# A change to a kernel

A Trainium2 kernel in raw Bass. Each change is traced through the code before it is run; then its result is given, and at the end why.

## The inputs

From the reference program:

~~~python
kernel_name = 'mk_flamingo_gated_d2_seqx_r8_4b49d9'
~~~

The reference program's inputs, by name, type and shape:

~~~text
x: float32 [8, 128, 128]
ctx_1024: float32 [8, 128, 128]
g_xattn: float32 [2]
g_ffn: float32 [2]
L0_xattn_wq: float32 [128, 128]
L0_xattn_bq: float32 [128]
L0_xattn_wk: float32 [128, 128]
L0_xattn_bk: float32 [128]
L0_xattn_wv: float32 [128, 128]
L0_xattn_bv: float32 [128]
L0_xattn_wo: float32 [128, 128]
L0_xattn_bo: float32 [128]
L0_ffn_Wg: float32 [16, 128]
L0_ffn_W1: float32 [16, 128, 128]
L0_ffn_b1: float32 [16, 128]
L0_ffn_W2: float32 [16, 128, 128]
L0_ffn_b2: float32 [16, 128]
L0_ffn_W3: float32 [16, 128, 128]
L0_ffn_b3: float32 [16, 128]
L1_xattn_Wq: float32 [128, 128]
L1_xattn_bq: float32 [128]
L1_xattn_Wk: float32 [128, 128]
L1_xattn_bk: float32 [128]
L1_xattn_Wv: float32 [128, 128]
L1_xattn_bv: float32 [128]
L1_ffn_weight: float32 [128, 128]
L1_ffn_aux_weight1: float32 [128, 128]
L1_ffn_aux_weight2: float32 [128, 128]
L1_ffn_bias: float32 [128]
~~~

## The kernel

This version passes the check below. Parts that the changes do not touch are left out, as marked.

~~~python
import numpy as np
import concourse.bass as bass
from concourse import mybir
from contextlib import ExitStack
F32 = mybir.dt.float32
F32R = mybir.dt.float32r
BF16 = mybir.dt.bfloat16
F16 = mybir.dt.float16
U32 = mybir.dt.uint32
ALU = mybir.AluOpType
ACT = mybir.ActivationFunctionType
AX = mybir.AxisListType.X
P = 128
D = 128
B = 8
HALVES = 2
HB = B // HALVES
HT = HB * P
T = B * P
H = 16
HD = D // H
# ... lines 22 to 30 left out
(W_V, W_O, W_Q1, W_K1, W_F, W_A1, W_A2, W_G, W_LOW) = (0, 256, 384, 512, 640, 768, 896, 1024, 1024 + E)
# ... lines 32 to 34 left out
MAX_ROW = HD * len(Q_PARTS)
TWO_ONES = 0x3F803F80
GROUPS = 4
GH = H // GROUPS
# ... lines 39 to 41 left out
VC = 3 * HD + 1
RING = 4
SETS = (range(0, HB), range(HB, HB + 2), range(HB + 2, B))
# ... lines 45 to 52 left out
def flamingo(nc, x, ctx_t, w_a, w_b, rows, gates, b2, w_big, b_cols, out):
    scale0 = float(HD) ** -0.5
    scale1 = float(D) ** -0.5
    web_dram = nc.dram_tensor("web_dram", [E, T], F32, kind="Internal").ap()
    stack = ExitStack()
    with stack:
        def sb(name, shape, dt=F32):
            return stack.enter_context(nc.sbuf_tensor(name, shape, dt))
        def sem(name):
            return stack.enter_context(nc.semaphore(name))
        def set_seqs(k):
            return slice(SETS[k].start, SETS[k].stop)
        def set_tok(k):
            return slice(SETS[k].start * P, SETS[k].stop * P)
        def set_cols(k):
            return slice(0, len(SETS[k]) * P)
        def norm_range(norm, k):
            return seqs_range(k) if norm <= 2 else SETS[k]
        def flat(ap):
            return ap.rearrange("p b t -> p (b t)")
        x0 = sb("x0", [P, B, D])
        x1 = sb("x1", [P, B, D])
        x2 = x0
        x3 = x1
        xn = sb("xn", [P, B, D])
        xn_t = sb("xn_t", [P, T])
        xh = sb("xh", [P, T], F32R)
        xl = sb("xl", [P, T], F32R)
# ... lines 81 to 87 stand in the diff
        b2_twice = sb("b2_twice", [E, D])
        wh = sb("wh", [P, E, 3 * D], F32R)
        wl = sb("wl", [P, E, 3 * D], F32R)
        bcol = sb("bcol", [P, E, 3])
        stats = sb("stats", [P, B, 6])
        mv = sb("mv", [P, B, 2])
        var_eps = sb("var_eps", [P, B])
        rstd = sb("rstd", [P, B])
        minus_half = sb("minus_half", [P, B])
        identb = sb("identb", [P, P], BF16)
        rest = x1[:, :, :].rearrange("p b d -> p (b d)").rearrange("p (s t) -> p s t", s=2)
# ... lines 99 to 105 stand in the diff
        negm_rows = sb("negm_rows", [2 * H, 2, P], BF16)
        o_sum = sb("o_sum", [P, 2, D])
        o_nat = sb("o_nat", [P, 2, D])
        o_t = sb("o_t", [P, 2, P])
        den = sb("den", [P, 2, H])
        wf = sb("wf", [P, 2, D])
        raw = sb("raw", [P, B, E])
# ... lines 113 to 122 left out
        wt_t = sb("wt_t", [E, T])
        with ExitStack() as first:
# ... lines 125 to 127 left out
            pe_free = flat(pe[:, :, :]).bitcast(BF16)
            parts = [once(f"parts{n}", [P, 3, HT], BF16) for n in range(2)]
            parts += [pe_free[:, n * 3 * HT:(n + 1) * 3 * HT].rearrange("p (s t) -> p s t", s=3) for n in range(2)]
            p1 = once("p1", [P, RING, GH * P], F16)
            p2 = once("p2", [P, RING, GH * P], F16)
        hh = sb("hh", [P, HRING, HT], F32R)
        hl = sb("hl", [P, HRING, HT], F32R)
        qs_free = qs[:, :, :].rearrange("p h t -> p (h t)").bitcast(F32)
# ... lines 136 to 143 stand in the diff
        den1 = sb("den1", [P, 2, B])
        ps = stack.enter_context(nc.psum_tensor("ps", [P, 8, 512], F32))
        ident = wa[:, A_ID:A_ID + P]
        x_in, ctx_in = ([sem(f"{n}_in{h}") for h in range(HALVES)] for n in ("x", "ctx"))
        wa_in, wb_in, row_in, gate_in, b2_in, bcol_in = (
            sem(n) for n in ("wa_in", "wb_in", "row_in", "gate_in", "b2_in", "bcol_in"))
        rows_in = [sem(f"rows_in{n}") for n in range(4)]
        negm_in = [sem(f"negm_in{n}") for n in range(2)]
        web_in = [sem(f"web_in{n}") for n in range(WEB)]
        raw_in = [sem(f"raw_in{n}") for n in range(len(CHUNKS))]
        wt_out = sem("wt_out")
        out_done = sem("out_done")
        vec = sem("vec")
        vec_u = sem("vec_u")
        pads, pools_ready = sem("pads"), sem("pools_ready")
        var_ready, rstd_ready, xn_ready, xn_tr, xn_t_ready = (
            sem(n) for n in ("var_ready", "rstd_ready", "xn_ready", "xn_tr", "xn_t_ready"))
        proj_ready, part1, rest_ready, part2, part3 = (
# ... lines 162 to 169 stand in the diff
        st_ready, exp_done, p2_pool, p2_vec, av_done = (
            sem(n) for n in ("st_ready", "exp_done", "p2_pool", "p2_vec", "av_done"))
        o_done, o_proj, x1_done = (sem(n) for n in ("o_done", "o_proj", "x1_done"))
        x_split, gate_mm, gate_evac, gate_exp, wts_ready, wts_tr, wt_evac, b2_ready, b2_mm, low_done = (
            sem(n) for n in ("x_split", "gate_mm", "gate_evac", "gate_exp", "wts_ready", "wts_tr", "wt_evac",
                             "b2_ready", "b2_mm", "low_done"))
        a_ready, c_ready, act_t, h0_done, mult_done, hi_done, w2_done = (
# ... lines 177 to 185 stand in the diff
        def tok(b):
            return slice(b * P, (b + 1) * P)
        def half(h):
            return slice(h * HT, (h + 1) * HT)
        def seqs(h):
            return slice(h * HB, (h + 1) * HB)
        def seqs_range(h):
            return range(h * HB, (h + 1) * HB)
# ... lines 194 to 212 left out
        def stage_bank(stage, k):
            n = ("experts", "norm 3", "queries", "scores", "probabilities", "values", "norm 4", "last").index(stage)
            return (6, 0, 2)[k] + n % 2
        def norm_bank(norm, h):
            return 4 + h if norm == 1 else (0, 6)[h] if norm == 2 else stage_bank(f"norm {norm}", h)
# ... lines 218 to 221 left out
        block = stack.enter_context(nc.Block())
        @block.sync
        def _(sp):
            x_t = x.rearrange("b t d -> t b d")
            sp.dma_start(x0[:, seqs(0), :], x_t[:, seqs(0), :]).then_inc(x_in[0], 16)
            sp.dma_start(wa[:, :], w_a).then_inc(wa_in, 16)
            sp.dma_start(x0[:, seqs(1), :], x_t[:, seqs(1), :]).then_inc(x_in[1], 16)
# ... lines 229 to 235 stand in the diff
                sp.wait_ge(pads, n + 1)
                for part, ready in enumerate((part1, part2, part3)):
                    sp.wait_ge(ready, n + 1)
                    for r, term in enumerate(terms):
                        if term == part:
                            sp.dma_start(dst[r * HD:(r + 1) * HD, :, half(n // 2)],
                                         parts[n][:, part, :]).then_inc(rows_in[n], 16)
            sp.dma_start(b2_sb[:, :], b2).then_inc(b2_in, 16)
            sp.dma_start(bcol[:, :, 1:3], b_cols).then_inc(bcol_in, 16)
            def bring_weights(c):
                lo, hi = CHUNKS[c]
                dst = w_first if c == 0 else w_rest[:, lo - EARLY:hi - EARLY, :]
                sp.dma_start(dst, w_big[:, lo:hi, :]).then_inc(raw_in[c], 16)
            sp.wait_ge(v_proj, 4)
            sp.wait_ge(k1_proj, 2)
            bring_weights(0)
            for b in range(B):
                sp.wait_ge(t_evac, t_before_negm(b) + 1)
                sp.dma_start(qs[MAX_ROW:MAX_ROW + 2, :, tok(b)], negm_rows[:, b % 2, :]).then_inc(negm_in[b % 2], 16)
            def store_weights(h):
                sp.wait_ge(wt_evac, h + 1)
                sp.dma_start(web_dram[:, half(h)], wt_t[:, half(h)]).then_inc(wt_out, 16)
                sp.wait_ge(wt_out, 16 * (h + 1))
            def spread(u, e, s, h):
                wait(sp, mult_done, u - (WEB - 1))
                sp.dma_start(web[:, s, :], web_dram[bass.ds(e, 1), half(h)].partition_broadcast(P))\
                    .then_inc(web_in[s], 16)
            sp.wait_ge(st_ready, NG)
# ... lines 264 to 269 left out
            with sp.Fori(WEB, E - WEB + 1, WEB) as e:
# ... lines 271 to 273 left out
            with sp.Fori(0, E - WEB + 1, WEB) as e:
# ... lines 275 to 277 left out
            for k in range(len(SETS)):
                sp.wait_ge(x4_done, k + 1)
                sp.dma_start(out_t[:, set_seqs(k), :], x4[:, set_seqs(k), :]).then_inc(out_done, 16)
            sp.wait_ge(out_done, 16 * len(SETS))
        @block.gpsimd
        def _(pool):
            def root(norm, k):
                bs = norm_range(norm, k)
                pool.wait_ge(var_ready, norm_count(norm, k))
# ... lines 287 to 294 stand in the diff
            pool.memset(ks[:, :, HT:T].bitcast(U32), TWO_ONES).then_inc(pads, 1)
            pool.memset(qs[:, :, HT:T].bitcast(U32), 0).then_inc(pads, 1)
# ... lines 297 to 303 stand in the diff
                pool.tensor_tensor(v_parts[:, hv, 0:HD], vf, v_parts[:, hv, HD:2 * HD], ALU.subtract).then_inc(v_done, 1)
            def split13(e):
                pool.wait_ge(w_hi, e + 1)
                pool.tensor_tensor(wl[:, bass.ds(e, 1), 0:2 * D], w_of(e)[:, :, 0:2 * D],
                                   wh[:, bass.ds(e, 1), 0:2 * D].bitcast(F32), ALU.subtract).then_inc(w13_lo, 1)
            for j in range(NG):
# ... lines 310 to 318 left out
            def weight(u, s, w):
# ... lines 320 to 323 left out
                pool.tensor_tensor(hw[:, w, :], h0[:, s, :], web[:, w, :], ALU.mult).then_inc(mult_done, 1)
# ... lines 325 to 333 left out
                weight(u, u % 2, u % WEB)
                if u == 1:
                    root(2, 1)
                if u == E + 5:
                    root(3, 0)
            for norm, k in NORMS[NORMS.index((4, 0)):]:
# ... lines 340 to 345 stand in the diff
                act.wait_ge(proj_ready, n + 1)
                act.activation(parts[n][:, 0, :], ps[:, n, :], ACT.Identity, bias=wa[:, col:col + 1]).then_inc(part1, 1)
            def second_part(n):
                act.wait_ge(rest_ready, n + 1)
                act.activation(parts[n][:, 1, :], rest[:, n % 2, :], ACT.Copy).then_inc(part2, 1)
            for h in range(HALVES):
                first_part(2 * h)
                act.wait_ge(xn_tr, h + 1)
                act.activation(xn_t[:, half(h)], ps[:, 4 + h, :], ACT.Copy).then_inc(xn_t_ready, 1)
                second_part(2 * h)
                first_part(2 * h + 1)
                second_part(2 * h + 1)
# ... lines 358 to 378 stand in the diff
            act.activation(b2_twice[:, :], b2_sb[:, :], ACT.Copy, scale=2.0).then_inc(b2_ready, 1)
            def norm_out(norm, k):
                bs = norm_range(norm, k)
                columns, src = slice(bs.start * P, bs.stop * P), ps[:, norm_bank(norm, k), 0:len(bs) * P]
                act.wait_ge(xn_tr, norm_count(norm, k))
                if norm == 2:
                    act.activation(xh[:, columns], src, ACT.Copy)
                act.activation(xn_t[:, columns], src, ACT.Copy).then_inc(xn_t_ready, 1)
            def gate_exponential(h):
                act.wait_ge(gate_evac, h + 1)
                act.activation(sg[:, seqs(h), :], raw[:, seqs(h), :], ACT.Exp, scale=-1.0).then_inc(gate_exp, 1)
            def high_w(e):
                if isinstance(e, int):
                    act.wait_ge(raw_in[[e < hi for lo, hi in CHUNKS].index(True)], 16)
                act.activation(wh[:, bass.ds(e, 1), :], w_of(e), ACT.Copy).then_inc(w_hi, 1)
            def high_h(u):
# ... lines 395 to 397 left out
                act.activation(hh[:, w, :], hw[:, w, :], ACT.Copy).then_inc(hi_done, 1)
            def first_product(u, e, s):
                act.wait_ge(a_ready, u + 1)
                wait(act, h0_done, u - 1)
                act.activation(a1[:, s, :], ps[:, s, :], ACT.Identity,
                               bias=bcol[:, bass.ds(e, 1), 1:2].rearrange("p e o -> p (e o)"))
# ... lines 404 to 409 stand in the diff
                    gate_exponential(0)
                if step in (STEP_EXP - 6, STEP_EXP - 4):
                    high_w(0 if step == STEP_EXP - 6 else 1)
                j = step - ST_LAG
                if j == 0:
                    act.wait_ge(rows_in[2], 16 * len(K_PARTS))
                    act.wait_ge(rows_in[3], 16 * len(Q_PARTS))
                if 0 <= j < NG:
                    act.wait_ge(st_ready, j + 1)
                    wait_p2(act, j - RING)
                    act.activation(pe[:, j % RING, :], ps[:, 2 + j % 2, :], ACT.Exp, scale=scale0)
                    wait(act, av_done, j - RING + 1)
                    act.activation(p1[:, j % RING, :], ps[:, 2 + j % 2, :], ACT.Exp, scale=scale0).then_inc(exp_done, 1)
                if step % GROUPS == 1:
                    b = step // GROUPS - 1
                    if 0 <= b < B:
# ... lines 426 to 428 left out
                        act.activation(negm_rows[:, b % 2, :], ps[0:2 * H, 6, 0:P // 2].bitcast(BF16),
                                       ACT.Copy).then_inc(t_evac, 1)
                    b = step // GROUPS - 4
                    if 0 <= b < B:
                        act.wait_ge(t_ready, t_before_o(b) + 1)
                        wait(act, o_proj, b - 1)
                        act.activation(o_t[:, b % 2, :], ps[:, 6, 0:P], ACT.Copy).then_inc(t_evac, 1)
# ... lines 436 to 439 left out
            def y_out(k):
                h, first = divmod(SETS[k].start, HB)
                act.wait_ge(w2_done, E * (h + 1))
                act.activation(y_t[:, set_tok(k)], ps[:, 4 + h, first * P:(first + len(SETS[k])) * P],
                               ACT.Copy).then_inc(y_evac, 1)
            def queries(k):
                act.wait_ge(q1_mm, k + 1)
                act.activation(q1_t[:, set_tok(k)], ps[:, stage_bank("queries", k), set_cols(k)], ACT.Identity,
                               bias=wa[:, A_COL + 2:A_COL + 3]).then_inc(q1_evac, 1)
            def exponentials(k):
                act.wait_ge(negm1_done, k + 1)
                for i, b in enumerate(SETS[k]):
                    e = act.activation(pr[:, b, :], ps[:, stage_bank("scores", k), tok(i)], ACT.Exp, scale=scale1,
# ... lines 453 to 460 stand in the diff
                if u >= 3:
                    high_h(u - 3)
                first_product(u, u % E, u % 2)
                if u == 4:
                    norm_out(2, 1)
                if u == 7:
# ... lines 467 to 477 left out
            late = (1, 2)
            for k in late:
                y_out(k)
            norm_out(4, 0)
            for k in late:
                norm_out(3, k)
            for k in late:
                queries(k)
            last_tanh(0)
            for k in late:
                exponentials(k)
            for k in late:
                norm_out(4, k)
            for k in late:
                last_tanh(k)
        @block.tensor
        def _(pe_):
# ... lines 495 to 497 left out
            def gate_scores(h):
                pe_.wait_ge(xn_t_ready, norm_count(2, h))
                for i in range(HB):
                    m = pe_.matmul(ps[:, gate_bank(h), i * E:(i + 1) * E], xn_t[:, tok(h * HB + i)],
                                   wb[:, W_G:W_G + E], start=True, stop=True)
                m.then_inc(gate_mm, 1)
            def turn_weights(h):
                pe_.wait_ge(wts_ready, h + 1)
                pe_.wait_ge(low_done, h + 1)
                for i in range(HB):
                    t = pe_.transpose(ps[0:E, wts_bank(h), tok(i)], wts[:, h * HB + i, :], ident)
                t.then_inc(wts_tr, 1)
            def turn_sequences(bs, bank):
                for i, b in enumerate(bs):
                    t = pe_.transpose(ps[:, bank, tok(i)], xn[:, b, :], ident)
                t.then_inc(xn_tr, 1)
            pe_.wait_ge(wa_in, 16)
            for h in range(HALVES):
                pe_.wait_ge(ctx_in[h], 16)
                pe_.matmul(ps[:, 2 * h, :], wa[:, A_WK:A_WK + D], ctx_sb[:, half(h)], start=True,
                           stop=True).then_inc(proj_ready, 1)
                pe_.wait_ge(xn_ready, h + 1)
                turn_sequences(seqs_range(h), 4 + h)
# ... lines 521 to 541 stand in the diff
                for bank, col, freed, ready in ((u % 2, 0, act_t, a_ready), (2 + u % 2, D, h0_done, c_ready)):
                    wait(pe_, freed, u - 1)
                    cols = slice(col, col + D)
                    pe_.matmul(ps[:, bank, :], wh[:, e, cols], xh[:, half(h)], start=True, stop=False)
                    pe_.matmul(ps[:, bank, :], wh[:, e, cols], xl[:, half(h)], start=False, stop=False)
# ... lines 547 to 552 stand in the diff
                if step == STEP_N2 + 3:
                    gate_scores(0)
                if step == STEP_N2 + 8:
                    turn_weights(0)
                j = step
                if j < NG:
                    b, g = divmod(j, GROUPS)
                    if j % (GROUPS * HB) == 0:
                        for n in (0, 1):
                            pe_.wait_ge(rows_in[2 * (b // HB) + n], 16 * len(Q_PARTS))
# ... lines 563 to 565 left out
                    for i in range(GH):
                        m = pe_.matmul(ps[:, j % 2, tok(i)], qs[:, g * GH + i, tok(b)], ks[:, g * GH + i, tok(b)],
# ... lines 568 to 572 left out
                if 0 <= j < NG:
# ... lines 574 to 577 left out
                    for i in range(GH):
                        m = pe_.matmul(ps[:, 2 + j % 2, tok(i)], ks[:, g * GH + i, tok(b)], qs[:, g * GH + i, tok(b)],
# ... lines 580 to 582 left out
                if 0 <= j < NG:
                    b, g = divmod(j, GROUPS)
                    if j == 0:
                        pe_.wait_ge(k1_evac, 2)
                    if j % (GROUPS * HB) == 0:
                        pe_.wait_ge(v_done, b // HB + 1)
# ... lines 589 to 591 left out
                    for i in range(GH):
                        hd = g * GH + i
                        pe_.matmul(ps[:, 4 + b % 2, hd * VC:(hd + 1) * VC], p1[:, j % RING, tok(i)],
                                   v_parts[:, b * H + hd, :], start=True, stop=True)
                        m = pe_.matmul(ps[:, 4 + b % 2, hd * VC + HD:(hd + 1) * VC], p2[:, j % RING, tok(i)],
                                       v_parts[:, b * H + hd, HD:VC], start=False, stop=True, skip_group_check=True)
                    m.then_inc(av_done, 1)
                if step % GROUPS == 1:
                    b = step // GROUPS - 1
# ... lines 601 to 606 stand in the diff
                                      identb[:, :]).then_inc(t_ready, 1)
                    b = step // GROUPS - 4
                    if 0 <= b < B:
                        pe_.wait_ge(o_done, b + 1)
                        wait(pe_, t_evac, t_before_o(b))
                        pe_.transpose(ps[:, 6, 0:P], o_nat[:, b % 2, :], ident).then_inc(t_ready, 1)
                if step % GROUPS == 2:
                    b = step // GROUPS - 4
                    if 0 <= b < B:
                        pe_.wait_ge(t_evac, t_before_o(b) + 1)
# ... lines 617 to 623 stand in the diff
                        pe_.wait_ge(low_done, 1)
                        pe_.wait_ge(wt_evac, 1)
                        pe_.wait_ge(exp_done, NG)
                    up((step - STEP_EXP) // 2)
            def down(u):
                h, e = divmod(u, E)
                pe_.wait_ge(lo_done[u % 2], u + 2 - u % 2)
                wait(pe_, w2_lo, min(u, E - 1) + 1)
                y = ps[:, 4 + h, :]
                cols = slice(2 * D, 3 * D)
# ... lines 634 to 637 left out
            def open_sum(h):
                pe_.wait_ge(wt_evac, h + 1)
                pe_.matmul(ps[:, 4 + h, :], b2_twice[:, :], wt_t[:, half(h)], start=True, stop=True).then_inc(b2_mm, 1)
            def y_back(k):
                pe_.wait_ge(y_evac, k + 1)
                for i, b in enumerate(SETS[k]):
                    t = pe_.transpose(ps[:, stage_bank("experts", k), tok(i)], y_t[:, tok(b)], ident)
                t.then_inc(y_tr, 1)
            def queries(k):
                pe_.wait_ge(xn_t_ready, norm_count(3, k))
                pe_.matmul(ps[:, stage_bank("queries", k), set_cols(k)], wb[:, W_Q1:W_Q1 + D], xn_t[:, set_tok(k)],
                           start=True, stop=True).then_inc(q1_mm, 1)
            def scores(k):
                pe_.wait_ge(q1_evac, k + 1)
                for i, b in enumerate(SETS[k]):
                    m = pe_.matmul(ps[:, stage_bank("scores", k), tok(i)], q1_t[:, tok(b)], k1_t[:, tok(b)],
                                   start=True, stop=True)
                m.then_inc(s1_mm, 1)
            def turn_probabilities(k):
                pe_.wait_ge(p_done, k + 1)
                for i, b in enumerate(SETS[k]):
                    t = pe_.transpose(ps[:, stage_bank("probabilities", k), tok(i)], pr[:, b, :], ident)
                t.then_inc(p_tr, 1)
            def by_values(k):
                pe_.wait_ge(p_evac, k + 1)
                for i, b in enumerate(SETS[k]):
                    m = pe_.matmul(ps[:, stage_bank("values", k), tok(i)], pr_t[:, b, :], v1[:, b, :],
                                   start=True, stop=True)
                m.then_inc(av1_mm, 1)
# ... lines 667 to 674 stand in the diff
            open_sum(0)
            for u in range(EARLY, 2 * E):
                if u == E:
                    pe_.wait_ge(low_done, 2)
                up(u)
                if u >= HRING:
                    down(u - HRING)
# ... lines 682 to 703 left out
            late = (1, 2)
            for k in late:
                y_back(k)
            norm_turn(4, 0)
            for k in late:
                norm_turn(3, k)
            for k in late:
                queries(k)
            last_product(0)
            for k in late:
                scores(k)
            for k in late:
                turn_probabilities(k)
            for k in late:
                by_values(k)
            for k in late:
                norm_turn(4, k)
            for k in late:
                last_product(k)
        @block.vector
        def _(dve):
# ... lines 725 to 729 left out
            def statistics(src, bs):
                for b in bs:
                    s = dve.bn_stats(stats[:, b, :], src[:, b, :])
                link(s)
                for b in bs:
                    s = dve.bn_aggr(mv[:, b, :], stats[:, b, :])
                link(s)
                dve.tensor_scalar(var_eps[:, bs.start:bs.stop], mv[:, bs.start:bs.stop, 1:2]
                                  .rearrange("p b o -> p (b o)"), EPS, None, ALU.add).then_inc(var_ready, 1)
            def scaled(src, bs):
                for b in bs:
                    s = dve.tensor_scalar(xn[:, b, :], src[:, b, :], mv[:, b, 0:1], rstd[:, b:b + 1], ALU.subtract,
                                          ALU.mult)
# ... lines 743 to 746 left out
            def norm_low(h):
                dve.wait_ge(xn_t_ready, norm_count(2, h))
                dve.tensor_tensor(xl[:, half(h)], ps[:, norm_bank(2, h), :], xh[:, half(h)].bitcast(F32),
                                  ALU.subtract).then_inc(low_done, 1)
            def gate_out(h):
                dve.wait_ge(gate_mm, h + 1)
                dve.tensor_copy(raw[:, seqs(h), :], ps[:, gate_bank(h), 0:HB * E].rearrange("p (b e) -> p b e", b=HB))\
                    .then_inc(gate_evac, 1)
            def compare_groups(h):
                r, g = raw[:, seqs(h), :], gmax[:, seqs(h), :]
                dve.memset(cand[:, seqs(h), 0:4], BIG)
# ... lines 758 to 760 left out
                mine = g.unsqueeze(3).broadcast_to([P, HB, G, G])
                other = g.unsqueeze(2).broadcast_to([P, HB, G, G])
                dve.tensor_tensor(cmp_a[:, seqs(h)], other, mine, ALU.is_gt)
                link(dve.tensor_tensor(cmp_b[:, seqs(h)], other, mine, ALU.is_ge))
            def rank_groups(h):
                above, level, place = cmp_a[:, seqs(h)], cmp_b[:, seqs(h)], rank[:, seqs(h), :]
                before = wb[:, W_LOW:W_LOW + G * G].rearrange("p (g o) -> p g o", g=G).unsqueeze(1)\
                    .broadcast_to([P, HB, G, G])
                link(dve.tensor_tensor(level, level, before, ALU.mult))
                link(dve.tensor_tensor(above, above, level, ALU.max))
                link(dve.tensor_reduce(place, above, AX, ALU.add))
            def candidates(h):
                r, place = raw[:, seqs(h), :], rank[:, seqs(h), :]
                link(dve.tensor_scalar(place, place, 2.0, -BIG, ALU.is_ge, ALU.mult))
                link(dve.tensor_tensor(cand[:, seqs(h), 4:4 + E].rearrange("p b (g e) -> p b g e", g=G),
                                       r.rearrange("p b (g e) -> p b g e", g=G),
                                       place.unsqueeze(3).broadcast_to([P, HB, G, EG]), ALU.add))
# ... lines 778 to 784 left out
            def sigmoids(h):
                sig = sg[:, seqs(h)]
                dve.wait_ge(gate_exp, h + 1)
                link(dve.tensor_scalar(sig, sig, 1.0, None, ALU.add))
                link(dve.reciprocal(sig, sig))
            def share(h):
                sig, chosen, w, total = (t[:, seqs(h)] for t in (sg, left, wts, wsum))
                link(dve.scalar_tensor_tensor(w, chosen[:, :, 4:4 + E], (BIG + TAKEN) / 2, sig, ALU.is_ge, ALU.mult))
                link(dve.tensor_reduce(total, w, AX, ALU.add))
                link(dve.reciprocal(total, total))
                link(dve.tensor_scalar(total, total, ROUTE_SCALE / 2, None, ALU.mult))
                dve.tensor_tensor(w, w, total.unsqueeze(2).broadcast_to([P, HB, E]), ALU.mult).then_inc(wts_ready, 1)
            def weights_out(h):
                dve.wait_ge(wts_tr, h + 1)
                dve.tensor_copy(wt_t[:, half(h)], ps[0:E, wts_bank(h), :]).then_inc(wt_evac, 1)
# ... lines 800 to 804 left out
            def product(u):
                e, s = u % E, u % 2
                dve.wait_ge(act_t, u + 1)
                dve.scalar_tensor_tensor(uu[:, s, :], th[:, s, :], 1.0, a1[:, s, :], ALU.add,
                                         ALU.mult).then_inc(vec_u, 1)
# ... lines 810 to 814 left out
                dve.scalar_tensor_tensor(h0[:, s, :], ps[:, 2 + s, :], bcol[:, e, 2:3], uu[:, s, :], ALU.add,
                                         ALU.mult).then_inc(h0_done, 1)
# ... lines 817 to 820 left out
            for h in range(HALVES):
                dve.wait_ge(x_in[h], 16)
                statistics(x0, seqs_range(h))
            for h in range(HALVES):
                normalise(1, h, x0)
            for n in range(4):
                col = A_COL + (1 - n % 2)
                dve.wait_ge(part1, n + 1)
                wait(dve, part2, n - 1)
                r = rest[:, n % 2, :]
                dve.scalar_tensor_tensor(r, ps[:, n, :], wa[:, col:col + 1], parts[n][:, 0, :], ALU.add,
# ... lines 832 to 851 stand in the diff
                    statistics(x1, seqs_range(0))
                if step == STEP_N2 + 1:
                    normalise(2, 0, x1)
                if step == STEP_N2 + 3:
                    norm_low(0)
                if step == STEP_N2 + 4:
# ... lines 858 to 873 left out
                if j < NG:
# ... lines 875 to 880 left out
                    if g == GROUPS - 1:
                        dve.wait_ge(max_done, j + 1)
                        wait(dve, t_ready, t_before_negm(b - 2) + 1 if b >= 2 else 0)
                        link(dve.tensor_copy(negm_parts[:, b % 2, 0:H], negm[:, b % 2, :]))
                        dve.tensor_tensor(negm_parts[:, b % 2, H:2 * H], negm[:, b % 2, :], negm_parts[:, b % 2, 0:H],
# ... lines 886 to 892 left out
                if step % GROUPS == 0:
                    b = step // GROUPS - 4
                    if 0 <= b < B:
                        dve.wait_ge(av_done, GROUPS * (b + 1))
                        wait(dve, t_ready, t_before_o(b - 2) + 1 if b >= 2 else 0)
                        o = ps[:, 4 + b % 2, 0:H * VC].rearrange("p (h v) -> p h v", h=H)
                        dve.tensor_reduce(o_sum[:, b % 2, :].rearrange("p (h d) -> p h d", h=H),
                                          o[:, :, 0:3 * HD].rearrange("p h (t d) -> p h d t", t=3), AX, ALU.add)
                        link(dve.reciprocal(den[:, b % 2, :], o[:, :, 3 * HD:VC].rearrange("p h v -> p (h v)")))
                        dve.tensor_tensor(o_nat[:, b % 2, :].rearrange("p (h d) -> p h d", h=H),
                                          o_sum[:, b % 2, :].rearrange("p (h d) -> p h d", h=H),
                                          den[:, b % 2, :].unsqueeze(2).broadcast_to([P, H, HD]),
                                          ALU.mult).then_inc(o_done, 1)
                if step % GROUPS == 3:
# ... lines 907 to 913 stand in the diff
                dve.wait_ge(y_tr, k + 1)
                link(dve.scalar_tensor_tensor(flat(x2[:, set_seqs(k), :]), ps[:, stage_bank("experts", k), set_cols(k)],
                                              tg[:, 2:3], flat(x1[:, set_seqs(k), :]), ALU.mult, ALU.add))
                statistics(x2, SETS[k])
            def maxima(k):
                dve.wait_ge(s1_mm, k + 1)
                link(dve.tensor_reduce(negm1[:, 0, set_seqs(k)],
                                       ps[:, stage_bank("scores", k), set_cols(k)].rearrange("p (b k) -> p b k", k=P),
                                       AX, ALU.max, negate=True))
                dve.tensor_scalar(negm1[:, 1, set_seqs(k)], negm1[:, 0, set_seqs(k)], scale1, None,
                                  ALU.mult).then_inc(negm1_done, 1)
            def probabilities_out(k):
                dve.wait_ge(p_tr, k + 1)
                dve.tensor_copy(flat(pr_t[:, set_seqs(k), :]),
                                ps[:, stage_bank("probabilities", k), set_cols(k)]).then_inc(p_evac, 1)
                link(dve.reciprocal(den1[:, 1, set_seqs(k)], den1[:, 0, set_seqs(k)]))
                link(dve.tensor_scalar(den1[:, 1, set_seqs(k)], den1[:, 1, set_seqs(k)], tg[:, 1:2], None, ALU.mult))
            def after_attention(k):
                dve.wait_ge(av1_mm, k + 1)
                for i, b in enumerate(SETS[k]):
                    m = dve.scalar_tensor_tensor(x3[:, b, :], ps[:, stage_bank("values", k), tok(i)],
# ... lines 935 to 946 stand in the diff
                                         x3[:, set_seqs(k), :], ALU.mult, ALU.add).then_inc(x4_done, 1)
            dve.wait_ge(x1_done, B)
            statistics(x1, seqs_range(1))
            for u in range(EARLY, 2 * E):
                if u >= 3 and u % 2:
                    low_h(u - 3)
# ... lines 953 to 980 left out
            low_h(2 * E - 2)
            low_h(2 * E - 1)
            after_attention(0)
            late = (1, 2)
            after_experts(1)
            normalise(4, 0, x3)
# ... lines 987 to 993 stand in the diff
            for k in late:
                probabilities_out(k)
            for k in late:
# ... lines 997 to 1004 stand in the diff
    import concourse.bacc as bacc
    from concourse.bass_utils import run_bass_kernel_spmd
    v = {name: np.asarray(a) for name, a in inputs.items()}
    def by_depth(a):
        return a.reshape(H, HD, -1).transpose(1, 0, 2).reshape(D, -1)
    low = np.tril(np.ones((G, G), np.float32), -1).reshape(1, G * G)
    arrays = {
        "x": v["x"],
        "ctx_t": v["ctx_1024"].reshape(T, D).T,
        "w_a": np.concatenate([
            by_depth(v["L0_xattn_wk"]).T, by_depth(v["L0_xattn_wq"]).T, np.eye(P, dtype=np.float32),
            by_depth(v["L0_xattn_bq"]), by_depth(v["L0_xattn_bk"]),
            v["L1_xattn_bq"][:, None], v["L1_xattn_bk"][:, None]], axis=1),
        "w_b": np.concatenate([
            v["L0_xattn_wv"].T, v["L1_xattn_Wv"], v["L0_xattn_wo"].T, v["L1_xattn_Wq"], v["L1_xattn_Wk"],
            v["L1_ffn_weight"].T, v["L1_ffn_aux_weight1"].T, v["L1_ffn_aux_weight2"], v["L0_ffn_Wg"].T,
            np.repeat(low, P, axis=0)], axis=1),
        "rows": np.concatenate([v["L0_xattn_bo"], v["L0_xattn_bv"], v["L1_xattn_bv"], v["L1_ffn_bias"]])[None],
# ... lines 1023 to 1025 left out
        "b_cols": np.stack([v["L0_ffn_b1"].T, v["L0_ffn_b3"].T], axis=2),
# ... lines 1027 to 1036 left out
~~~

## The check

Each version is built for the chip and then run in the instruction-level simulator with its race detector on. The run must end, and the outputs must be finite and agree with the reference within bounds. A version can fail by a data race, a semaphore race, a deadlock, NaN or inf, wrong values, a read of memory that it has not written, or a refusal by the build. The simulator fills memory that was never written with NaN and refuses most reads of bytes that still belong to an earlier tile.

## Change 1, to the kernel above

~~~diff
--- before.py
+++ after.py
@@ -81,7 +81,8 @@
         ctx_sb = sb("ctx_sb", [P, T])
         wa = sb("wa", [P, A_W])
         wb = sb("wb", [P, B_W])
-        row_sb = sb("row_sb", [P, 4 * D])
+        row_sb = sb("row_sb", [1, 4 * D])
+        ones_row = sb("ones_row", [1, P])
         gate_sb = sb("gate_sb", [P, 4])
         tg = sb("tg", [P, 4])
         b2_sb = sb("b2_sb", [E, D])
@@ -99,7 +100,8 @@
         qs = sb("qs", [P, H, T], BF16)
         ks = sb("ks", [P, H, T], BF16)
         v_parts = sb("v_parts", [P, B * H, VC], BF16)
-        v1 = sb("v1", [P, B, D])
+        values = sb("values", [P, 2, B, D])
+        v0_flat, v1 = flat(values[:, 0, :, :]), values[:, 1, :, :]
         k1_t = sb("k1_t", [P, T])
         negm = sb("negm", [P, 2, H])
         negm_parts = sb("negm_parts", [P, 2, 2 * H], BF16)
@@ -136,8 +138,8 @@
         a1, th, uu, h0 = (qs_free[:, n * T:(n + 1) * T].rearrange("p (s t) -> p s t", s=2) for n in range(4))
         web, hw = (qs_free[:, n * T:(n + 2) * T].rearrange("p (s t) -> p s t", s=4) for n in (4, 6))
         ks_free = ks[:, :, :].rearrange("p h t -> p (h t)").bitcast(F32)
-        y_t, q1_t, pr, pr_t, ff, fft, x4 = (ks_free[:, n * T:(n + 1) * T] for n in range(7))
-        pr, pr_t, ff, fft, x4 = (t.rearrange("p (b t) -> p b t", b=B) for t in (pr, pr_t, ff, fft, x4))
+        y_t, q1_t, pr, pr_t, fft, x4 = (ks_free[:, n * T:(n + 1) * T] for n in range(6))
+        pr, pr_t, fft, x4 = (t.rearrange("p (b t) -> p b t", b=B) for t in (pr, pr_t, fft, x4))
         w_first = ctx_sb[:, 0:EARLY * 3 * D].rearrange("p (e w) -> p e w", e=EARLY)
         w_rest = ks_free[:, 0:(E - EARLY) * 3 * D].rearrange("p (e w) -> p e w", e=E - EARLY)
         negm1 = sb("negm1", [P, 2, B])
@@ -162,8 +164,8 @@
             sem(n) for n in ("proj_ready", "part1", "rest_ready", "part2", "part3"))
         v_proj, v_evac, v_part1, v_rest, v_part2, v_done = (
             sem(n) for n in ("v_proj", "v_evac", "v_part1", "v_rest", "v_part2", "v_done"))
-        k1_proj, k1_evac, wf_mm, wf_evac, tg_ready, identb_ready, xb_ready, bcol_ready = (
-            sem(n) for n in ("k1_proj", "k1_evac", "wf_mm", "wf_evac", "tg_ready", "identb_ready", "xb_ready",
+        k1_proj, k1_evac, wf_mm, wf_evac, tg_ready, identb_ready, bcol_ready = (
+            sem(n) for n in ("k1_proj", "k1_evac", "wf_mm", "wf_evac", "tg_ready", "identb_ready",
                              "bcol_ready"))
         s_ready, max_done, negm_ready, t_ready, t_evac = (
             sem(n) for n in ("s_ready", "max_done", "negm_ready", "t_ready", "t_evac"))
@@ -177,9 +179,9 @@
             sem(n) for n in ("a_ready", "c_ready", "act_t", "h0_done", "mult_done", "hi_done", "w2_done"))
         lo_done = [sem(f"lo_done{n}") for n in range(2)]
         w_hi, w13_lo, w2_lo = (sem(n) for n in ("w_hi", "w13_lo", "w2_lo"))
-        y_evac, y_tr, q1_mm, q1_evac, s1_mm, negm1_done, p_done, p_tr, p_evac, av1_mm, f_mm, f_add, f_tanh, x4_done = (
+        y_evac, y_tr, q1_mm, q1_evac, s1_mm, negm1_done, p_done, p_tr, p_evac, av1_mm, f_mm, f_tanh, x4_done = (
             sem(n) for n in ("y_evac", "y_tr", "q1_mm", "q1_evac", "s1_mm", "negm1_done", "p_done", "p_tr", "p_evac",
-                             "av1_mm", "f_mm", "f_add", "f_tanh", "x4_done"))
+                             "av1_mm", "f_mm", "f_tanh", "x4_done"))
         def wait(eng, s, count):
             if not isinstance(count, int) or count > 0:
                 eng.wait_ge(s, count)
@@ -229,7 +231,7 @@
             for h in range(HALVES):
                 sp.dma_start(ctx_sb[:, half(h)], ctx_t[:, half(h)]).then_inc(ctx_in[h], 16)
             sp.dma_start(wb[:, :], w_b).then_inc(wb_in, 16)
-            sp.dma_start(row_sb[:, :], rows.partition_broadcast(P)).then_inc(row_in, 16)
+            sp.dma_start(row_sb[:, :], rows).then_inc(row_in, 16)
             sp.dma_start(gate_sb[:, :], gates.partition_broadcast(P)).then_inc(gate_in, 16)
             for n in range(4):
                 dst, terms = (qs, Q_PARTS) if n % 2 else (ks, K_PARTS)
@@ -287,8 +289,9 @@
                 pool.tensor_tensor(rstd[:, bs.start:bs.stop], var_eps[:, bs.start:bs.stop],
                                    minus_half[:, bs.start:bs.stop], ALU.pow).then_inc(rstd_ready, 1)
             pool.memset(minus_half[:, :], -0.5).then_inc(pools_ready, 1)
+            pool.memset(ones_row[:, :], 1.0).then_inc(pools_ready, 1)
             pool.memset(ks[:, :, 0:HT].bitcast(U32), TWO_ONES).then_inc(pads, 1)
-            pool.wait_ge(pools_ready, 1)
+            pool.wait_ge(pools_ready, 2)
             for h in range(HALVES):
                 root(1, h)
             pool.memset(qs[:, :, 0:HT].bitcast(U32), 0).then_inc(pads, 1)
@@ -297,7 +300,7 @@
             pool.memset(v_parts[:, :, VC - 1:VC], 1.0).then_inc(pools_ready, 1)
             for h in range(HALVES):
                 hv = slice(h * HB * H, (h + 1) * HB * H)
-                vf = flat(xn[:, seqs(h), :]).rearrange("p (n d) -> p n d", d=HD)
+                vf = v0_flat[:, half(h)].rearrange("p (n d) -> p n d", d=HD)
                 pool.wait_ge(v_part1, h + 1)
                 pool.tensor_tensor(vf, vf, v_parts[:, hv, 2 * HD:3 * HD], ALU.subtract).then_inc(v_rest, 1)
                 pool.wait_ge(v_part2, h + 1)
@@ -340,6 +343,8 @@
                 root(norm, k)
         @block.scalar
         def _(act):
+            act.wait_ge(pools_ready, 1)
+            act.activation(identb[:, 0:1], minus_half[:, 0:1], ACT.Exp)
             act.wait_ge(wa_in, 16)
             def first_part(n):
                 col = A_COL + (1 - n % 2)
@@ -358,21 +363,28 @@
             act.activation(identb[:, :], ident, ACT.Copy).then_inc(identb_ready, 1)
             act.wait_ge(gate_in, 16)
             act.activation(tg[:, :], gate_sb[:, :], ACT.Tanh).then_inc(tg_ready, 1)
+            def values_out(n):
+                act.wait_ge(v_proj, n + 1)
+                act.activation(values[:, :, 2 * n:2 * n + 2, :],
+                               ps[:, 6 + n % 2, :].rearrange("p (i w d) -> p w i d", i=2, w=2),
+                               ACT.Copy).then_inc(v_evac, 1)
+            def values_parts(h):
+                hv = slice(h * HB * H, (h + 1) * HB * H)
+                vf = v0_flat[:, half(h)].rearrange("p (n d) -> p n d", d=HD)
+                act.wait_ge(v_evac, 2 * h + 2)
+                act.activation(v_parts[:, hv, 2 * HD:3 * HD], vf, ACT.Copy).then_inc(v_part1, 1)
+                act.wait_ge(v_rest, h + 1)
+                act.activation(v_parts[:, hv, HD:2 * HD], vf, ACT.Copy).then_inc(v_part2, 1)
+            values_out(0)
+            values_out(1)
             for h in range(HALVES):
                 act.wait_ge(k1_proj, h + 1)
                 act.activation(k1_t[:, half(h)], ps[:, 4 + h, :], ACT.Identity,
                                bias=wa[:, A_COL + 3:A_COL + 4]).then_inc(k1_evac, 1)
-            for n in range(2):
-                act.wait_ge(wf_mm, n + 1)
-                act.activation(wf[:, n, :], ps[:, 7, 0:D], ACT.Copy).then_inc(wf_evac, 1)
-            act.wait_ge(pools_ready, 2)
-            for h in range(HALVES):
-                hv = slice(h * HB * H, (h + 1) * HB * H)
-                vf = flat(xn[:, seqs(h), :]).rearrange("p (n d) -> p n d", d=HD)
-                act.wait_ge(v_evac, 2 * h + 2)
-                act.activation(v_parts[:, hv, 2 * HD:3 * HD], vf, ACT.Copy).then_inc(v_part1, 1)
-                act.wait_ge(v_rest, h + 1)
-                act.activation(v_parts[:, hv, HD:2 * HD], vf, ACT.Copy).then_inc(v_part2, 1)
+            values_out(2)
+            values_out(3)
+            act.wait_ge(pools_ready, 3)
+            values_parts(0)
             act.wait_ge(bcol_in, 16)
             act.activation(bcol[:, :, 0:1], bcol[:, :, 1:2], ACT.Copy, scale=0.5).then_inc(bcol_ready, 1)
             act.wait_ge(b2_in, 16)
@@ -404,6 +416,12 @@
                 act.activation(th[:, s, :], ps[:, s, :], ACT.Tanh, scale=0.5,
                                bias=bcol[:, bass.ds(e, 1), 0:1].rearrange("p e o -> p (e o)")).then_inc(act_t, 1)
             for step in range(STEPS):
+                if step in (2, 3):
+                    n = step - 2
+                    act.wait_ge(wf_mm, n + 1)
+                    act.activation(wf[:, n, :], ps[:, 7, 0:D], ACT.Copy).then_inc(wf_evac, 1)
+                if step == 6:
+                    values_parts(1)
                 if step == STEP_N2 + 2:
                     norm_out(2, 0)
                 if step == STEP_N2 + 4:
@@ -453,8 +471,9 @@
                                        bias=negm1[:, 1, b:b + 1], accum_out=den1[:, 0, b:b + 1])
                 e.then_inc(p_done, 1)
             def last_tanh(k):
-                act.wait_ge(f_add, k + 1)
-                act.activation(fft[:, set_seqs(k), :], ff[:, set_seqs(k), :], ACT.Tanh).then_inc(f_tanh, 1)
+                act.wait_ge(f_mm, k + 1)
+                act.activation(flat(fft[:, set_seqs(k), :]), ps[:, stage_bank("last", k), set_cols(k)],
+                               ACT.Tanh).then_inc(f_tanh, 1)
             for u in range(EARLY, 2 * E):
                 if u + AHEAD < E:
                     high_w(u + AHEAD)
@@ -521,21 +540,21 @@
                 pe_.wait_ge(xn_t_ready, h + 1)
                 pe_.matmul(ps[:, 2 * h + 1, :], wa[:, A_WQ:A_WQ + D], xn_t[:, half(h)], start=True,
                            stop=True).then_inc(proj_ready, 1)
-            pe_.wait_ge(wb_in, 16)
-            for n in range(4):
+            def project_values(n):
                 wait(pe_, v_evac, n - 1)
                 for i in range(2):
-                    m = pe_.matmul(ps[:, 6 + n % 2, i * 2 * D:(i + 1) * 2 * D], ctx_sb[:, tok(2 * n + i)],
-                                   wb[:, W_V:W_V + 2 * D], start=True, stop=True)
+                    v = ps[:, 6 + n % 2, i * 2 * D:(i + 1) * 2 * D]
+                    pe_.matmul(v, ctx_sb[:, tok(2 * n + i)], wb[:, W_V:W_V + 2 * D], start=True, stop=False)
+                    m = pe_.matmul(v, ones_row[:, :], row_sb[:, D:3 * D], start=False, stop=True)
                 m.then_inc(v_proj, 1)
+            pe_.wait_ge(wb_in, 16)
+            pe_.wait_ge(row_in, 16)
+            pe_.wait_ge(pools_ready, 2)
+            project_values(0)
+            project_values(1)
             for h in range(HALVES):
                 pe_.matmul(ps[:, 4 + h, :], wb[:, W_K1:W_K1 + D], ctx_sb[:, half(h)], start=True,
                            stop=True).then_inc(k1_proj, 1)
-            pe_.wait_ge(v_evac, 4)
-            pe_.matmul(ps[:, 7, 0:D], wb[:, W_A1:W_A1 + D], wb[:, W_A2:W_A2 + D], start=True,
-                       stop=True).then_inc(wf_mm, 1)
-            pe_.wait_ge(wf_evac, 1)
-            pe_.matmul(ps[:, 7, 0:D], wb[:, W_F:W_F + D], wf[:, 0, :], start=True, stop=True).then_inc(wf_mm, 1)
             def up(u):
                 h, e = divmod(u, E)
                 wait(pe_, w13_lo, min(u, E - 1) + 1)
@@ -547,6 +566,15 @@
                     pe_.matmul(ps[:, bank, :], wl[:, e, cols], xh[:, half(h)], start=False,
                                stop=True).then_inc(ready, 1)
             for step in range(STEPS):
+                if step in (1, 2):
+                    project_values(step + 1)
+                if step == 3:
+                    pe_.wait_ge(v_evac, 4)
+                    pe_.matmul(ps[:, 7, 0:D], wb[:, W_A1:W_A1 + D], wb[:, W_A2:W_A2 + D], start=True,
+                               stop=True).then_inc(wf_mm, 1)
+                if step == 4:
+                    pe_.wait_ge(wf_evac, 1)
+                    pe_.matmul(ps[:, 7, 0:D], wb[:, W_F:W_F + D], wf[:, 0, :], start=True, stop=True).then_inc(wf_mm, 1)
                 if step == STEP_N2 + 2:
                     pe_.wait_ge(max_done, NG)
                     norm_turn(2, 0)
@@ -601,6 +629,7 @@
                     if 0 <= b < B:
                         if b == 0:
                             pe_.wait_ge(identb_ready, 1)
+                            pe_.wait_ge(v_evac, 4)
                         pe_.wait_ge(negm_ready, b + 1)
                         wait(pe_, t_evac, t_before_negm(b))
                         pe_.transpose(ps[0:2 * H, 6, 0:P // 2].bitcast(BF16), negm_parts[:, b % 2, :],
@@ -617,7 +646,8 @@
                         if b == 0:
                             pe_.wait_ge(wf_evac, 2)
                         wait(pe_, x1_done, b)
-                        pe_.matmul(ps[:, 7, 0:D], o_t[:, b % 2, :], wb[:, W_O:W_O + D], start=True,
+                        pe_.matmul(ps[:, 7, 0:D], o_t[:, b % 2, :], wb[:, W_O:W_O + D], start=True, stop=False)
+                        pe_.matmul(ps[:, 7, 0:D], ones_row[:, :], row_sb[:, 0:D], start=False,
                                    stop=True).then_inc(o_proj, 1)
                 if step in (STEP_EXP, STEP_EXP + 2):
                     if step == STEP_EXP:
@@ -667,8 +697,9 @@
             def last_product(k):
                 pe_.wait_ge(xn_t_ready, norm_count(4, k))
                 for i, b in enumerate(SETS[k]):
-                    m = pe_.matmul(ps[:, stage_bank("last", k), tok(i)], xn_t[:, tok(b)], wf[:, 1, :],
-                                   start=True, stop=True)
+                    f = ps[:, stage_bank("last", k), tok(i)]
+                    pe_.matmul(f, xn_t[:, tok(b)], wf[:, 1, :], start=True, stop=False)
+                    m = pe_.matmul(f, ones_row[:, :], row_sb[:, 3 * D:4 * D], start=False, stop=True)
                 m.then_inc(f_mm, 1)
             pe_.wait_ge(o_done, B)
             pe_.wait_ge(b2_ready, 1)
@@ -832,20 +863,7 @@
                                          ALU.subtract).then_inc(rest_ready, 1)
                 dve.wait_ge(part2, n + 1)
                 dve.tensor_tensor(parts[n][:, 2, :], r, parts[n][:, 1, :], ALU.subtract).then_inc(part3, 1)
-            dve.wait_ge(row_in, 16)
-            dve.wait_ge(xn_tr, HALVES)
-            for n in range(4):
-                dve.wait_ge(v_proj, n + 1)
-                bank = ps[:, 6 + n % 2, :].rearrange("p (i w) -> p i w", i=2)
-                bv = row_sb[:, D:3 * D]
-                two = slice(2 * n, 2 * n + 2)
-                dve.tensor_tensor(xn[:, two, :], bank[:, :, 0:D], bv[:, 0:D].unsqueeze(1).broadcast_to([P, 2, D]),
-                                  ALU.add)
-                dve.tensor_tensor(v1[:, two, :], bank[:, :, D:2 * D],
-                                  bv[:, D:2 * D].unsqueeze(1).broadcast_to([P, 2, D]), ALU.add).then_inc(v_evac, 1)
             dve.wait_ge(tg_ready, 1)
-            dve.scalar_tensor_tensor(x0[:, :, :], row_sb[:, 0:D].unsqueeze(1).broadcast_to([P, B, D]), tg[:, 0:1],
-                                     x0[:, :, :], ALU.mult, ALU.add).then_inc(xb_ready, 1)
             for step in range(STEPS):
                 if step == STEP_N2:
                     dve.wait_ge(x1_done, HB)
@@ -907,7 +925,6 @@
                     b = step // GROUPS - 4
                     if 0 <= b < B:
                         dve.wait_ge(o_proj, b + 1)
-                        dve.wait_ge(xb_ready, 1)
                         dve.scalar_tensor_tensor(x1[:, b, :], ps[:, 7, 0:D], tg[:, 0:1], x0[:, b, :], ALU.mult,
                                                  ALU.add).then_inc(x1_done, 1)
             def after_experts(k):
@@ -935,12 +952,6 @@
                                                  den1[:, 1, b:b + 1], x2[:, b, :], ALU.mult, ALU.add)
                 link(m)
                 statistics(x3, SETS[k])
-            def last_bias(k):
-                dve.wait_ge(f_mm, k + 1)
-                dve.tensor_tensor(ff[:, set_seqs(k), :],
-                                  ps[:, stage_bank("last", k), set_cols(k)].rearrange("p (b d) -> p b d", d=D),
-                                  row_sb[:, 3 * D:4 * D].unsqueeze(1).broadcast_to([P, len(SETS[k]), D]),
-                                  ALU.add).then_inc(f_add, 1)
             def result(k):
                 dve.wait_ge(f_tanh, k + 1)
                 dve.scalar_tensor_tensor(x4[:, set_seqs(k), :], fft[:, set_seqs(k), :], tg[:, 3:4],
@@ -987,7 +998,6 @@
             after_experts(2)
             for k in late:
                 normalise(3, k, x2)
-            last_bias(0)
             for k in late:
                 maxima(k)
             result(0)
@@ -997,8 +1007,6 @@
                 after_attention(k)
             for k in late:
                 normalise(4, k, x3)
-            for k in late:
-                last_bias(k)
             for k in late:
                 result(k)
 def kernel(**inputs):
~~~

### Trace

1. The diff, in order.
- `row_sb` shrinks to `[1, 4*D]`; `ones_row` `[1, P]` is new.
- `v1` becomes half of `values` `[P, 2, B, D]`; `v0_flat` is the other half.
- `ff` goes; `fft` and `x4` move down one slot of `ks_free`.
- Semaphores `xb_ready` and `f_add` go.
- The rows DMA loses its broadcast.
- Pool adds the `ones_row` memset; `pools_ready` now ends at 3. Its value split reads `v0_flat`.
- ACT gains an early Exp into `identb`, `values_out`, `values_parts`, the `wf` copies at steps 2 and 3, and `values_parts(1)` at step 6. `last_tanh` reads PSUM.
- PE adds bias matmuls and moves `project_values(2)`, `project_values(3)` and both `wf` products into steps 1 to 4.
- DVE loses the value evacuation, the `x0` bias and `last_bias`.

2. Space. `values` adds 4096 bytes over the old `v1` and `ones_row` 512; a one-partition tensor still reserves its bytes on all partitions, so `row_sb` saves nothing. Growth is 4608 bytes. Sizes such as `HRING` and lines 113-122 are left out, so the total cannot be formed; this remains a small risk.

3. Are the row operands defined? The host array `"rows"` ends in `[None]`, so it is `[1, 512]` and matches `row_sb`. PE waits `row_in` 16 and `pools_ready` 2 before its first bias matmul. `ones_row` is the second Pool increment. Every printed row_sb read is now on PE, with K=1: stationary `[1,128]`, moving `[1,256]` or `[1,128]`, all fp32 from partition 0. These are legal shapes.

4. Do the counts of `pools_ready` hold? Increments: `minus_half` 1, `ones_row` 2, the `v_parts` memset 3. Waits: ACT 1 then 3, Pool 2, PE 2. The third increment comes after Pool's own wait for 2, all increments are from Pool, and ACT needs only `minus_half` at 1. Each count covers the memset it needs.

5. The early Exp writes `identb[:, 0:1]`, later overwritten by `activation(identb[:, :], ident, ACT.Copy)`. Can the two writes cross? ACT is strict FIFO by the Trainium skill's tensor-engine page. Moreover `first_part(0)` increments `part1`, DVE waits it before `rest_ready`, and `second_part` waits `rest_ready` before ACT reaches the Copy. The value exp(-0.5) is finite and overwritten, and the chain of semaphores orders the pair.

6. PSUM accumulation in `project_values`. Bank 6 for n=0: i=0 start at columns 0:256, add the bias there; then i=1 start at 256:512, add the bias. The Trainium skill's PSUM page says a start clears bits over the whole bank, not data. Group i=0 has finished by the time i=1 starts, so no partial sum is lost. The `o_proj` pair and the `last_product` pairs also close each group before the next start.

7. Bank reuse. n=0 bank 6, n=1 bank 7, n=2 bank 6 after `v_evac` 1, n=3 bank 7 after `v_evac` 2. ACT's `values_out(n)` increments once each. The first `wf` product writes bank 7 after `v_evac` 4; the second after `wf_evac` 1. `o_proj` writes bank 7 at step 18 after `wf_evac` 2. The transpose into bank 6 at step 5 follows `v_evac` 4. The k1 products in banks 4 and 5 follow PE's `xn_t_ready` waits for both halves.

8. Layout of `values_out`. Source column = i*256 + w*128 + d, viewed `p w i d`; destination `values[:, w, 2n+i, d]`. Both are `[P,2,2,D]`. w=0 is `wv.T` with bias row D:2D, w=1 is `Wv` with 2D:3D, matching the order in `rows`. `v0_flat[:, half(h)]` gives 64 blocks of 8, as does `hv`.

9. Deadlock across the early steps. ACT runs `values_out(0)`, `(1)`, two k1 copies, `values_out(2)`, which needs `v_proj` 3 from PE step 1. PE gets past step 0 with `rows_in[0]` and `rows_in[1]`, which SP issues from parts finished by ACT and DVE earlier. PE step 1 needs `v_evac` 1, step 2 needs 2: both already given. ACT `values_out(3)` needs PE step 2. ACT step 2 waits `wf_mm` 1 (PE step 3, needing `v_evac` 4, issued before ACT's loop). PE step 4 waits `wf_evac` 1 from ACT step 2, and ACT step 3 waits PE step 4. The order descends with no cycle. SP's `v_proj` 4 wait comes after all row DMAs, and PE reaches it at step 2.

10. Is Pool blocked too long? Its value loop sits before `for j in range(NG)`, and h=1 needs `v_part1` 2, now issued at ACT step 6. ACT's `wait_p2(act, j - RING)` first matters at j=4. `ST_LAG` is left out. However, the score-transpose product uses `qs` rows filled with `negm_rows`, whose first `t_evac` is at ACT step 5, after that step's exponential in program order. A lag of 5 or less would then lock the passing version too, if the product waits for those rows (that wait is unprinted). With a lag of 6 or more, ACT reaches `values_parts(1)` at the head of step 6, before any exponential. Its own wait for `v_rest` 2 needs only Pool and `v_part1` 2, so Pool is released.

11. Split values. Pool's first subtract writes `vf`, increments `v_rest`; ACT reads `vf`, increments `v_part2`; Pool waits and reads `vf` again. ACT's reads of `vf` follow `v_evac` 2h+2. PE's products for b=4 wait `v_done` 2.

12. Removed DVE waits. `xn_tr` guarded the overwrite of `xn`. The next DVE write of `xn` is `normalise(2, 0, x1)`, after `x1_done`, which follows `o_proj`; PE issued the norm-1 transposes before that and matmuls complete in order. `row_in` and `v_proj` guarded only removed reads. `tg` is still guarded by `tg_ready`.

13. Algebra. Formerly x1 = x0 + tg·bo + tg·(o Wo). Now x1 = tg·(o Wo + bo) + x0, equal up to fp32 rounding. `x2` aliases `x0` and is wholly written by `after_experts`, so it inherits nothing.

14. `last_tanh` waits `f_mm` k+1 and reads banks 7, 1, 3. Nothing later writes those banks: "norm 4" uses 6, 0, 2. DVE's last reader there, `after_attention(k)`, precedes normalise 4, whose `xn_t_ready` PE awaits. ACT reaches `last_tanh(0)` before `exponentials`; PE issues `last_product(0)` before `scores`; DVE's `maxima` need only `s1_mm`, then `result(0)` needs `f_tanh` 1. No circle.

15. Does the moved `x4` (floats 5120 to 6144) overlap `w_rest`? It may overlap its end, depending on the unprinted `E`. `result(0)` comes after `y_out(0)`, which needs `w2_done` E; those products waited `w2_lo` and `w13_lo` for all experts, so every raw weight has been read. `fft` takes the old `ff` slot under the same order.

16. Forecast. No fault was found. The riskiest new access is the late `values_parts(1)` with Pool blocked behind it; it closes because `if step == 6:` comes before the exponentials that wait for Pool. Left over are the unprinted space total and the unprinted lag. The version is expected to pass.

Verdict before the run: it passes the check (chance of passing: 85 in 100).

### Result

The version passed the check.

## Why change 1 passed

A near version failed with a data race:

~~~text
RaceCondition: Single-core race (core 0)
WRITE(stats) without proper synchronization with prior op WRITE(stats) which is Activation instruction #1, but this WRITE is only synchronized with Activation instructions through #0.
Prior Instruction I-532 : ACT Activation wait:S[pools_ready]>=1 out=[dt.float32@stats_set:[[48, 128], [1, 1]]] in=[dt.float32@minus_half_set:[[8, 128], [1, 1]], 0, 1, 0] func=ActivationFunctionType.Exp 
Current Instruction I-2423 : DVE BNStats wait:S[x_in0]>=16 out=[dt.float32@stats_set:[[48, 128], [1, 6]]] in=[dt.float32@x0_set:[[1024, 128], [1, 128]]] 
~~~

From that version to this one:

~~~diff
--- before.py
+++ after.py
@@ -345,5 +345,5 @@
         def _(act):
             act.wait_ge(pools_ready, 1)
-            act.activation(stats[:, 0, 0:1], minus_half[:, 0:1], ACT.Exp)
+            act.activation(identb[:, 0:1], minus_half[:, 0:1], ACT.Exp)
             act.wait_ge(wa_in, 16)
             def first_part(n):
~~~

The change adds an early ACT instruction whose output is only scratch: `act.activation(identb[:, 0:1], minus_half[:, 0:1], ACT.Exp)`, behind `pools_ready` at 1. The easiest place to break is its destination.

The near version wrote `stats[:, 0, 0:1]`. The message pairs that Exp with a DVE BNStats writing `stats` after only `x_in0` at 16. Nothing there orders DVE behind the Exp, since both inputs become ready independently; the message says DVE was synchronized with ACT only through instruction #0.

In this version the bytes belong to `identb`. Its next printed writer is ACT itself, `act.activation(identb[:, :], ident, ACT.Copy).then_inc(identb_ready, 1)`. The skill pages give ScalarE as strict FIFO. The code adds a chain as well: `part1` goes up on a later ACT instruction, DVE waits for it before `rest_ready`, and `second_part` waits for `rest_ready` before ACT reaches the Copy. PE reads `identb` only after `identb_ready`. The scratch value is never read.

The deciding rule, from the message, is that two engines' writes to the same bytes need a semaphore path. The other moves keep theirs by printed waits: `v_evac` for banks 6 and 7, and `pools_ready` at 2 with `row_in` for the bias matmuls.

On a chip. No chip run of this version is shown, and a pass in the simulator leaves that open.

The trace in hindsight. The forecast was right. Step 5 decided it: it asked whether the Exp's write and the later writer of `identb` can cross, and closed that with the FIFO order and the `part1` to `rest_ready` chain. Step 16 ranked `values_parts(1)` as riskier than this write. 

Step 10 rested on the unprinted `ST_LAG`, the unprinted body of `wait_p2` and an unprinted wait. Step 9 passed over left-out waits in the PE loop, step 2 could not form the space total, and step 15 lacked `E`. The pass settles for the build and simulator that the space suffices and that no deadlock arises.

To carry over. When a dummy activation is added early, check who next writes or reads its scratch destination; another engine that waits only on its own input DMA is not ordered behind it.
